# A change to a kernel

A Trainium2 kernel in raw Bass. Each change is traced through the code before it is run; then its result is given, and at the end why.

## The inputs

From the reference program:

~~~python
kernel_name = 'mk_seq_preln_d1_jaxref_r8_9dc5e4'
~~~

The reference program's inputs, by name, type and shape:

~~~text
L0_attn_x: float32 [4, 1024, 128]
L0_attn_Wq: float32 [1024, 128]
L0_attn_Wk: float32 [1024, 128]
L0_attn_Wv: float32 [1024, 128]
L0_attn_Wo: float32 [128, 1024]
L0_attn_bo: float32 [128]
L0_ffn_w_gate: float32 [352, 128]
L0_ffn_w_up: float32 [352, 128]
L0_ffn_w_down: float32 [128, 352]
~~~

## The kernel

This version passes the check below. Parts that the changes do not touch are left out, as marked.

~~~python
import math
from contextlib import ExitStack
import concourse.bass as bass
from concourse import mybir
F32 = mybir.dt.float32
F32R = mybir.dt.float32r
BF16 = mybir.dt.bfloat16
F16 = mybir.dt.float16
U32 = mybir.dt.uint32
ALU = mybir.AluOpType
ACT = mybir.ActivationFunctionType
AX = mybir.AxisListType
P = 128
B, N, DIM = 4, 1024, 128
HEADS, DH = 16, 64
FF = 352
PAIRS = HEADS // 2
NPAIR = B * PAIRS
TILES = B * N // P
TB = N // P
HALF = N // 2
JT = N // P
IT = HALF // P
SLOTS = JT
QB = 16
FFC = [(0, 128), (128, 128), (256, 96)]
SCALE = float(DH) ** -0.5
LN_EPS = 1e-5
SM_EPS = 1e-10
LIFT = 64.0
EPS_LIFTED = SM_EPS * math.exp(SCALE * LIFT)
VC = 2 * DH + 1
OT = 256
LOW_POOL = 6
MAGIC_HALF = 1.5 * 2.0 ** 22
EXPONENT = 0x7F800000
JOBS = [("q0", 0, (0, 1), (0, 2), (0, 2)), ("m", 1, (0, 1), (0, 2), None), ("q1", 1, (0, 3), (0, 4), (0, 4)),
        ("k0", 0, (0, 5), (0, 6), (0, 6)), ("t0", 0, (0, 7), (1, 0), None), ("m", 0, (1, 1), (1, 2), None),
        ("k1", 1, (1, 1), (1, 2), (1, 2)), ("o0", 0, (1, 3), None, (1, 4)), ("t1", 1, (1, 5), (1, 6), None),
        ("h", 0, (1, 7), (2, 0), None), ("w2", 0, (1, 7), (2, 0), None), ("o1", 1, (1, 7), None, (2, 0)),
        ("m", 1, (2, 1), (2, 2), None), ("d", 1, (2, 3), None, (2, 4)), ("w0", 1, (2, 3), (2, 4), None),
        ("v0", 0, (2, 3), (2, 4), (2, 4)), ("x", 0, (2, 7), (3, 0), None), ("n0", 0, (2, 7), (3, 0), (3, 0)),
        ("w1", 0, (2, 7), (3, 0), None), ("v1", 1, (2, 7), (3, 0), (3, 0)), ("g", 0, (3, 1), (3, 2), (3, 2)),
        ("u", 1, (3, 1), None, (3, 2)), ("m", 1, (3, 3), (3, 4), None), ("n1", 0, (3, 3), (3, 4), (3, 4))]
ON_PE, ON_ACT, ON_DVE = 2, 3, 4
AT_H = ((3, 4), (0, 0), (1, 0), (1, 2))
AT_ROOT, AT_STATS, AT_X = (2, 0), (2, 0), ((2, 2), (2, 4), (2, 6), (2, 6))
AT_LN_STATS, AT_LN_MEAN, AT_LN = ((1, 0), (1, 4)), (1, 6), ((2, 2), (2, 4))
AT_W = ((1, 0), (1, 4), (1, 6), (1, 6))
W_QUANT = ((3, AT_W), (3, AT_X), (4, AT_W))
FIRST_FFN = PAIRS + 1
EARLY = (B - 1) * TB
def wait(eng, sem, n):
    if isinstance(n, int) and n <= 0:
        return
    eng.wait_ge(sem, n)
def flags(r):
    first = FIRST_FFN
    return 2 <= r <= NPAIR + 1, 1 <= r <= NPAIR, r < NPAIR, first <= r < first + EARLY, first < r <= first + EARLY
def runs(r, n):
    prev, cur, nxt, ffn_x, ffn_h = flags(r)
    name = JOBS[n][0][0]
    if name in "qkv":
        return nxt
    if name in "to":
        return prev
    if name in "xgu":
        return ffn_x
    if name in "hd":
        return ffn_h
    if name == "n":
        return r < B - 1
    if name == "w":
        return r == W_QUANT[int(JOBS[n][0][1])][0]
    return cur if JOBS[n][ON_PE][0] < 3 else nxt
def job_before(r, n):
    for back in range(2):
        if r - back < 0:
            return None
        for m in reversed(range(n if back == 0 else len(JOBS))):
            if JOBS[m][1] == JOBS[n][1] and runs(r - back, m):
                return m, back
    return None
def job_ready(g, r, n):
    def of(r, last=len(JOBS)):
        return sum(1 for m in range(last) if JOBS[m][1] == JOBS[n][1] and runs(r, m))
    return sum(of(a) for a in range(r)) + of(r) * (g - r) + of(r, n + 1)
def jobs_at(engine, r, k, s):
    return [n for n, job in enumerate(JOBS) if job[engine] == (k, s) and runs(r, n)]
def build(nc, x, wq, wk, wv, wo, bo, w_gate, w_up, w_down, out):
    with ExitStack() as ctx:
        def sb(name, shape, dt=F32):
            return ctx.enter_context(nc.sbuf_tensor(name, shape, dt))
        def psum(name, shape):
            return ctx.enter_context(nc.psum_tensor(name, shape, F32))
        def sem(name):
            return ctx.enter_context(nc.semaphore(name))
        ident = sb("ident", [P, P])
        x2 = sb("x2", [P, B, TB, DIM])
        xT = [sb(f"xT_{part}", [P, B, N], F16) for part in ("high", "low")]
        xn = sb("xn", [P, TB, DIM])
        bo_b = sb("bo_b", [P, DIM])
        eps = sb("ln_eps", [P, TB])
        half = sb("minus_half", [P, TB])
        var_eps = sb("var_eps", [P, TB])
        stats = sb("stats", [P, TB, 6])
        mv = sb("mv", [P, TB, 2])
        rstd = sb("rstd", [P, TB])
        q_hl = [sb(f"q_hl{n}", [P, N], F32R) for n in range(4)]
        q_hm = [sb(f"q_hm{n}", [DH + 2, N], F32R) for n in range(4)]
        k_hh = [sb(f"k_hh{n}", [P, N], F32R) for n in range(4)]
        k_l1 = [sb(f"k_l1{n}", [DH + 2, N], F32R) for n in range(4)]
        w_scale = sb("w_scale", [P, 3, PAIRS])
        pair_scale = sb("pair_scale", [P, 2])
        w_inv = sb("w_inv", [P, 3, PAIRS])
        wT = [sb(f"wT_{part}", [P, 3, PAIRS, P], F16) for part in ("high", "low")]
        wo_s = sb("wo_s", [P, PAIRS, DIM])
        v = [sb(f"v{n}", [P, JT, 2, VC + 1], F16) for n in range(2)]
        probs = [sb(f"probs{n}", [P, JT, HALF]) for n in range(2)]
        p_low = [sb(f"p_low{n}", [P, JT, HALF], F16) for n in range(2)]
        w_raw = probs[0][:, 0:6, :].rearrange("p a (b d) -> p (a b) d", d=DIM).rearrange("p (m a) d -> p m a d", m=3)
        negm = [sb(f"negm{n}", [P, IT]) for n in range(2)]
        mhl = sb("mhl", [P, 2, IT])
        m_row = [sb(f"m_row{n}", [2 * IT, P]) for n in range(2)]
        den = sb("den", [P, 2, 2])
        rden = sb("rden", [P, 2, 2])
        oscl = [sb(f"oscl{n}", [P, 2, 2 * DH]) for n in range(2)]
        o_n = [sb(f"o_n{n}", [P, TB, 2 * DH]) for n in range(2)]
        oT = sb("oT", [P, N])
        st = [psum(f"st{n}", [P, HALF]) for n in range(2)]
        sm = psum("sm", [P, 2, 512])
        ob = [psum(f"ob{n}", [P, 512]) for n in range(2)]
        mb = [psum(f"mb{n}", [P, 512]) for n in range(2)]
        s_x = [sem(f"x_loaded{b}") for b in range(B)]
        s_c = sem("consts_loaded")
        s_id = sem("ident_made")
        s_hf = sem("ln_consts_made")
        s_wl = [sem(f"{w}_loaded") for w in ("wq", "wk", "wv", "wo")]
        s_vs = sem("w_scale_step")
        s_ws = [sem(f"{w}_scaled") for w in ("wq", "wk", "wv", "wo")]
        s_ps = sem("pair_scale_made")
        s_wt = sem("w_turned")
        s_wh = sem("wT_high_made")
        s_we = sem("wT_low_made")
        s_init = sem("ones_made")
        s_dl = sem("ln_step")
        s_rs = sem("rstd_step")
        s_xn = sem("xn_made")
        s_xt = sem("xn_turned")
        s_xh = sem("xT_high_made")
        s_xe = sem("xT_low_made")
        s_hi = sem("hi_made")
        s_lo = sem("lo_made")
        s_dq = sem("q_hi_doubled")
        s_dk = sem("k_hi_doubled")
        s_vh = sem("v_high_made")
        s_ob = sem("o_taken")
        s_v = sem("v_made")
        s_lp = sem("p_low_by_pool")
        s_ld = sem("p_low_by_dve")
        s_st = sem("scores_t_ready")
        s_ex = sem("exp_done")
        s_sm = sem("scores_ready")
        s_mx = sem("max_taken")
        s_nm = sem("negmax_step")
        s_mr = sem("max_row_made")
        s_md = [sem(f"max_rows_placed{n}") for n in range(2)]
        s_pv = sem("pv_done")
        s_on = sem("o_normalised")
        s_nr = sem("norm_step")
        s_ot = sem("oT_made")
        s_x2 = sem("x2_added")
        s_bo = sem("bias_added")
        mb_ready = [sem(f"mb_ready{n}") for n in range(2)]
        s_out = sem("out_written")
        ffn = Ffn(nc, sb, sem, st, [sm[:, n, :] for n in range(2)], ob, mb, probs, xn,
                  (stats, mv, var_eps, rstd), (eps, half))
        def output_of(g, q, k, bank):
            back = 1 if bank == 0 else 2
            pq, pk = (q, k - back) if k >= back else (1 - q, k + 4 - back)
            return 2 * (4 * (g - 1) + k - back) + bank, pq, pk // 2, (pk % 2) * IT + 2 * bank
        def taken(m, g):
            name, unit = JOBS[m][0], JOBS[m][ON_PE][0]
            c = int(name[1:] or 0)
            if name[0] in "qk":
                return s_lo, 8 * g + (0 if name[0] == "q" else 4) + 2 * c + 2
            if name[0] == "v":
                return s_v, 2 * g + c + 1
            if name[0] == "t":
                return s_ot, 2 * (g - 2) + c + 1
            if name[0] == "o":
                return s_x2, 2 * (g - 2) + c + 1
            if name[0] == "n":
                return s_xe, 2 * (g + 1) + c + 1
            if name[0] == "w":
                return ffn.s_we, c + 1
            if name in ffn.taken:
                return ffn.taken[name], g - FIRST_FFN + (name in "xgu")
            return s_mr, 4 * (g - 1) + unit + 2
        def scale_of(name, h):
            m = "qk".index(name[0])
            return pair_scale[h * DH:(h + 1) * DH, m:m + 1]
        def low_part(eng, b, j, n):
            p = probs[b][:, j:j + n, :].rearrange("p j i -> p (j i)")
            return eng.tensor_tensor(p_low[b][:, j:j + n, :].rearrange("p j i -> p (j i)"), p,
                                     p.bitcast(BF16)[:, 1::2], ALU.subtract)
        def scale_w(eng, m):
            eng.tensor_tensor(w_raw[:, m, :, :], w_raw[:, m, :, :],
                              w_inv[:, m, :].unsqueeze(2).to_broadcast([P, PAIRS, DIM]), ALU.mult).then_inc(s_ws[m], 1)
        x_t = x.rearrange("b (t p) d -> p b t d", p=P)
        out_t = out.rearrange("b (t p) d -> p (b t) d", p=P)
        block = ctx.enter_context(nc.Block())
        def rounds(eng, body):
            def alone(r):
                body(r, r, (r + 1) % 2)
            for r in range(5):
                alone(r)
            with eng.Fori(2, FIRST_FFN // 2) as i:
                body(2 * i + 1, 5, 0)
                body(2 * i + 2, 6, 1)
            for r in range(FIRST_FFN, FIRST_FFN + 2):
                alone(r)
            with eng.Fori(FIRST_FFN // 2 + 1, NPAIR // 2 - 1) as i:
                body(2 * i + 1, FIRST_FFN + 2, 0)
                body(2 * i + 2, FIRST_FFN + 3, 1)
            for r in range(NPAIR - 1, NPAIR + 2):
                alone(r)
        @block.sync
        def _(sp):
            sp.dma_start(x2[:, 0, :, :], x_t[:, 0, :, :]).then_inc(s_x[0], 16)
            for m, w in enumerate((wq, wk, wv)):
                sp.dma_start(w_raw[:, m, :, :], w.rearrange("(a p) d -> p a d", p=P)).then_inc(s_wl[m], 16)
            sp.dma_start(bo_b[:, :], bo.partition_broadcast(P)).then_inc(s_c, 16)
            sp.dma_start(wo_s[:, :, :], wo.rearrange("a p d -> p a d")).then_inc(s_wl[3], 16)
# ... lines 235 to 237 left out
            def round_(g, r, q):
                prev, cur, nxt, ffn_x, ffn_h = flags(r)
                def place_max(k):
                    head, half = (k + 1) // 2 % 2, (k + 1) % 2
                    n, u = 2 * (q if k < 3 else 1 - q) + head, (k + 1) % 2
                    wait(sp, s_mr, 4 * (g - 1) + k + 2)
                    for part in range(2):
                        sp.dma_start(q_hm[n][DH + part:DH + part + 1, half * HALF:(half + 1) * HALF].bitcast(F32)
                                     .rearrange("a (t i) -> a t i", t=IT), m_row[u][part * IT:(part + 1) * IT, :]
                                     ).then_inc(s_md[u], 16)
                if cur:
                    place_max(0)
                if nxt:
                    n = 2 * (1 - q)
                    wait(sp, s_hi, 8 * g + 4)
                    for h in range(2):
                        sp.dma_start(q_hm[n + h][0:DH, :].bitcast(F32), q_hl[n + h][0:DH, :].bitcast(F32)).then_inc(s_dq, 16)
                if cur:
                    place_max(1)
                if nxt:
                    wait(sp, s_hi, 8 * g + 8)
                    for h in range(2):
                        sp.dma_start(k_hh[n + h][DH:P, :].bitcast(F32), k_hh[n + h][0:DH, :].bitcast(F32)).then_inc(s_dk, 16)
                if cur:
                    place_max(2)
                if ffn_h:
# ... lines 264 to 269 left out
        def _(pool):
# ... lines 271 to 278 left out
            def root(b):
                pool.wait_ge(s_dl, 3 * b + 3)
                pool.tensor_tensor(var_eps[:, :], mv[:, :, 1], eps[:, :], ALU.add).then_inc(s_rs, 1)
                pool.wait_ge(s_rs, 2 * b + 1)
                pool.tensor_tensor(rstd[:, :], var_eps[:, :], half[:, :], ALU.pow).then_inc(s_rs, 1)
            def bias(b):
                pool.wait_ge(s_xn, 2 * (b + 1))
                pool.tensor_tensor(x2[:, b, :, :], x2[:, b, :, :],
                                   bo_b[:, :].unsqueeze(1).to_broadcast([P, TB, DIM]), ALU.add).then_inc(s_bo, 1)
# ... lines 288 to 295 left out
            def round_(g, r, q):
                prev, cur, nxt, ffn_x, ffn_h = flags(r)
                for k in range(4):
                    for s in range(SLOTS):
                        if cur and s % 2 and s < LOW_POOL:
                            wait(pool, s_ex, 32 * (g - 1) + 8 * k + s + 1)
                            low_part(pool, k % 2, s - 1, 2).then_inc(s_lp, 1)
                        if s == 2 and (prev if k < 2 else cur):
                            join(g, q, k, 1)
                        if s == 6 and (prev if k < 1 else cur):
                            join(g, q, k, 0)
                        if ffn_x and (k, s) == AT_ROOT:
# ... lines 308 to 312 left out
            def join(g, q, k, bank):
                at, pq, head, t = output_of(g, q, k, bank)
                o = oscl[bank][:, :, :]
                wait(pool, s_ob, at + 1)
                pool.tensor_tensor(o_n[pq][:, t:t + 2, head * DH:(head + 1) * DH], o[:, :, 0:DH],
                                   o[:, :, DH:2 * DH], ALU.add).then_inc(s_on, 1)
# ... lines 319 to 321 left out
        def _(pe):
            pe.wait_ge(s_id, 2)
            def turn_x(bank, b, c):
                pe.wait_ge(s_xn, 2 * b + c + 1)
                for t in range(4):
                    last = pe.transpose(bank[:, t * P:(t + 1) * P], xn[:, 4 * c + t, :], ident[:, :])
                return last
# ... lines 329 to 341 left out
            def of_pair(w, m, g):
                return w[:, m, bass.ds(g % PAIRS, 1), :].rearrange("p a n -> p (a n)")
            def of_batch(x, g, at, n):
                return x[:, bass.ds(g // PAIRS, 1), at:at + n].rearrange("p a n -> p (a n)")
# ... lines 346 to 381 left out
            def round_(g, r, q):
                prev, cur, nxt, ffn_x, ffn_h = flags(r)
                for k in range(4):
                    head, half = k // 2, k % 2
                    unit = 4 * (g - 1) + k
                    def scores(s):
                        n = 2 * q + 1 if k < 2 else 2 * (1 - q)
                        if k == 2 and s == 0:
                            wait(pe, s_lo, 8 * (g + 1))
                            wait(pe, s_dk, 32 * (g + 1))
                        if s % 2 == 0:
                            wait(pe, s_mx, 4 * (unit + 2) + s // 2)
                        t = half * IT + s // 2
                        pe.matmul(sm[:, s % 2, :], q_hl[n][:, t * P:(t + 1) * P],
                                  k_hh[n][:, (s % 2) * 512:(s % 2 + 1) * 512], start=True, stop=True
                                  ).then_inc(s_sm, 1)
                    for s in range(SLOTS):
                        slot = 8 * k + s
                        has_max = cur if k < 2 else nxt
                        if has_max and s % 2:
                            scores(s)
                        if cur:
                            n = 2 * q + head
                            if slot == 0:
# ... lines 406 to 411 left out
                            pe.matmul(st[s % 2][:, :], k_l1[n][:, s * P:(s + 1) * P],
                                      q_hm[n][:, half * HALF:(half + 1) * HALF], start=False, stop=True
                                      ).then_inc(s_st, 1)
                        if prev if k == 0 else cur:
                            pq, ph = (1 - q, 1) if k == 0 else (q, (k - 1) // 2)
                            bank, low, t = s // 4, s // 2 % 2, 2 * (s // 4) + s % 2
                            if s % 4 == 0:
                                wait(pe, s_ob, 2 * (unit - 1) + bank - 1)
                            if k == 1 and s == 0:
                                wait(pe, s_v, 2 * g)
                            for j in range(JT):
                                if s == 0 and j == 0:
                                    wait(pe, s_ex, 8 * unit - 1)
                                if s == 0 and j == JT - 1:
                                    wait(pe, s_ex, 8 * unit)
                                if s == 2 and j == 0:
                                    wait(pe, s_lp, LOW_POOL // 2 * unit)
                                if s == 2 and j == LOW_POOL:
                                    wait(pe, s_ld, (JT - LOW_POOL) * unit)
                                if low:
                                    p = p_low[1 - k % 2][:, j, t * P:(t + 1) * P]
# ... lines 433 to 435 left out
                                last = pe.matmul(ob[bank][:, o:o + VC], p, v[pq][:, j, ph, 0:VC],
                                                 start=(j == 0 and s % 4 == 0), stop=(j == JT - 1 and low == 1),
                                                 skip_group_check=True)
                            if s % 4 == 3:
# ... lines 440 to 442 left out
                        for n in jobs_at(ON_PE, r, k, s):
                            job(JOBS[n][0], g, r, q, n)
                if r == B - 2:
                    pe.wait_ge(s_xe, 2 * B)
                if r == W_QUANT[2][0]:
                    pe.wait_ge(ffn.s_we, 3)
            rounds(pe, round_)
            ffn.tensor(pe, ident)
        @block.scalar
        def _(act):
            def high_x(b, c, bank):
                nc.scalar.activation(xT[0][:, b, c * HALF:(c + 1) * HALF], bank[:, :], ACT.Copy).then_inc(s_xh, 1)
            for c in range(2):
                act.wait_ge(s_xt, c + 1)
                high_x(0, c, mb[c])
            act.wait_ge(s_vs, 6)
            for a in range(PAIRS):
                last = nc.scalar.activation(w_raw[:, 1, a, :], w_raw[:, 1, a, :], ACT.Copy, scale=w_inv[:, 1, a:a + 1])
            last.then_inc(s_ws[1], 1)
            for n in range(6):
                act.wait_ge(s_wt, n + 1)
                nc.scalar.activation(wT[0][:, n // 2, n % 2 * 4:n % 2 * 4 + 4, :].rearrange("p a n -> p (a n)"),
                                     (st + ob + mb)[n][:, :], ACT.Copy).then_inc(s_wh, 1)
            def take(name, g, r, q, m):
                bank, c = mb[JOBS[m][1]], int(name[1:] or 0)
                cols = slice(c * HALF, (c + 1) * HALF)
                ready = job_ready(g, r, m)
                if name[0] in "qk":
                    if name == "q0":
                        wait(act, s_ps, g + 1)
                    wait(act, mb_ready[JOBS[m][1]], ready)
                    for h in range(2):
                        dst = (q_hl if name[0] == "q" else k_hh)[2 * (1 - q) + h]
                        nc.scalar.activation(dst[0:DH, cols], bank[h * DH:(h + 1) * DH, :], ACT.Copy,
                                             scale=scale_of(name, h)).then_inc(s_hi, 1)
                elif name[0] == "t":
                    wait(act, mb_ready[JOBS[m][1]], ready)
                    nc.scalar.activation(oT[:, cols], bank[:, :], ACT.Copy).then_inc(s_ot, 1)
                elif name[0] == "v":
                    wait(act, mb_ready[JOBS[m][1]], ready)
                    nc.scalar.activation(v[1 - q][:, 4 * c:4 * c + 4, :, 0:DH],
                                         bank[:, :].rearrange("p (t h d) -> p t h d", t=4, h=2), ACT.Copy).then_inc(s_vh, 1)
                elif name[0] == "n":
                    wait(act, mb_ready[JOBS[m][1]], ready)
                    high_x(r + 1, c, bank)
                elif name[0] == "w":
                    wait(act, mb_ready[JOBS[m][1]], ready)
                    ffn.take_weights(bank, c)
                elif name in "xgh":
                    wait(act, mb_ready[JOBS[m][1]], ready)
                    ffn.take_scalar(name, bank)
                elif name[0] == "m":
                    wait(act, mb_ready[JOBS[m][1]], ready)
                    nc.scalar.activation(m_row[(JOBS[m][ON_PE][0] + 1) % 2][:, :], bank[0:2 * IT, 0:P], ACT.Copy
                                         ).then_inc(s_mr, 1)
            def round_(g, r, q):
                prev, cur, nxt, ffn_x, ffn_h = flags(r)
                for k in range(4):
                    unit = 4 * (g - 1) + k
                    for s in range(SLOTS):
                        for n in jobs_at(ON_ACT, r, k, s):
                            take(JOBS[n][0], g, r, q, n)
                        if cur:
                            wait(act, s_st, 32 * (g - 1) + 8 * k + s + 1)
                            if s == 0:
                                wait(act, s_pv, 2 * (unit - 1))
                            nc.scalar.activation(probs[k % 2][:, s, :], st[s % 2][:, :], ACT.Exp, scale=SCALE
                                                 ).then_inc(s_ex, 1)
                        if s == 2 and (prev if k < 2 else cur):
                            scaled(g, q, k, 1)
                        if s == 6 and (prev if k < 1 else cur):
                            scaled(g, q, k, 0)
            def scaled(g, q, k, bank):
                at = output_of(g, q, k, bank)[0]
                wait(act, s_nr, 2 * at + 2)
                wait(act, s_on, at - 1)
                for t in range(2):
                    last = nc.scalar.activation(oscl[bank][:, t, :], ob[bank][:, t * OT:t * OT + 2 * DH], ACT.Copy,
                                                scale=rden[:, bank, t:t + 1])
                last.then_inc(s_ob, 1)
            rounds(act, round_)
            ffn.scalar(act)
        @block.vector
        def _(dve):
            def ln_stats(b, c):
                if c == 0:
                    dve.wait_ge(s_x[b], 16)
                    wait(dve, s_dl, 3 * b)
                for t in range(4 * c, 4 * c + 4):
                    last = nc.vector.bn_stats(stats[:, t, :], x2[:, b, t, :])
                last.then_inc(s_dl, 1)
            def ln_mean(b):
                dve.wait_ge(s_dl, 3 * b + 2)
                wait(dve, s_xn, 2 * b)
                for t in range(TB):
                    last = nc.vector.bn_aggr(mv[:, t, :], stats[:, t, :])
                last.then_inc(s_dl, 1)
            def ln(b, c):
                if c == 0:
                    dve.wait_ge(s_rs, 2 * b + 2)
                    wait(dve, s_xe, 2 * b)
                for t in range(4 * c, 4 * c + 4):
                    last = nc.vector.tensor_scalar(xn[:, t, :], x2[:, b, t, :], mv[:, t, 0:1], rstd[:, t:t + 1],
                                                   ALU.subtract, ALU.mult)
                last.then_inc(s_xn, 1)
            def low_x(b, c, bank):
                high = xT[0][:, b, c * HALF:(c + 1) * HALF]
                dve.wait_ge(s_xh, 2 * b + c + 1)
                nc.vector.tensor_tensor(xT[1][:, b, c * HALF:(c + 1) * HALF], bank[:, :], high, ALU.subtract
                                        ).then_inc(s_xe, 1)
            ln_stats(0, 0)
            ln_stats(0, 1)
            ln_mean(0)
            for m in range(3):
                dve.wait_ge(s_wl[m], 16)
                nc.vector.tensor_reduce(w_inv[:, m, :], w_raw[:, m, :, :], AX.X, ALU.max, apply_absolute_value=True
                                        ).then_inc(s_vs, 1)
            dve.wait_ge(s_vs, 3)
            nc.vector.tensor_scalar(w_inv[:, :, :], w_inv[:, :, :], 2.0 ** -100, None, ALU.max).then_inc(s_vs, 1)
            dve.wait_ge(s_vs, 4)
            nc.vector.tensor_scalar(w_scale[:, :, :].bitcast(U32), w_inv[:, :, :].bitcast(U32), EXPONENT, None,
                                    ALU.bitwise_and).then_inc(s_vs, 1)
            dve.wait_ge(s_vs, 5)
            nc.vector.reciprocal(w_inv[:, :, :], w_scale[:, :, :]).then_inc(s_vs, 1)
            dve.wait_ge(s_vs, 6)
            scale_w(nc.vector, 0)
            ln(0, 0)
            ln(0, 1)
            for n in range(6):
                if n == 2:
                    for c in range(2):
                        low_x(0, c, mb[c])
                dve.wait_ge(s_wh, n + 1)
                cols = slice(n % 2 * 4, n % 2 * 4 + 4)
                nc.vector.tensor_tensor(wT[1][:, n // 2, cols, :].rearrange("p a n -> p (a n)"), (st + ob + mb)[n][:, :],
                                        wT[0][:, n // 2, cols, :].rearrange("p a n -> p (a n)"), ALU.subtract
                                        ).then_inc(s_we, 1)
            for n in range(4):
                nc.vector.memset(k_l1[n][DH:DH + 2, :].bitcast(F32), 1.0).then_inc(s_init, 1)
            for n in range(2):
                nc.vector.memset(v[n][:, :, :, 2 * DH:VC], 1.0).then_inc(s_init, 1)
            def take(name, g, r, q, m):
                bank, c = mb[JOBS[m][1]], int(name[1:] or 0)
                cols = slice(c * HALF, (c + 1) * HALF)
                if name[0] in "qk":
                    for h in range(2):
                        n = 2 * (1 - q) + h
                        hi = (q_hl if name[0] == "q" else k_hh)[n][0:DH, cols]
                        lo = q_hl[n][DH:P, cols] if name[0] == "q" else k_l1[n][0:DH, cols]
                        wait(dve, s_hi, 8 * g + (0 if name[0] == "q" else 4) + 2 * c + h + 1)
                        nc.vector.scalar_tensor_tensor(out=lo, in0=bank[h * DH:(h + 1) * DH, :], scalar=scale_of(name, h),
                                                       in1=hi.bitcast(F32), op0=ALU.mult, op1=ALU.subtract).then_inc(s_lo, 1)
                elif name[0] == "v":
                    part = v[1 - q][:, 4 * c:4 * c + 4, :, :]
                    wait(dve, s_vh, 2 * g + c + 1)
                    nc.vector.tensor_tensor(part[:, :, :, DH:2 * DH], bank[:, :].rearrange("p (t h d) -> p t h d", t=4, h=2),
                                            part[:, :, :, 0:DH], ALU.subtract).then_inc(s_v, 1)
                elif name[0] == "n":
                    low_x(r + 1, c, bank)
                elif name in "gud":
                    wait(dve, mb_ready[JOBS[m][1]], job_ready(g, r, m))
                    ffn.take_vector(dve, name, bank, x2, g)
                elif name[0] == "o":
                    dst = x2[:, bass.ds((g - 2) // PAIRS, 1), 4 * c:4 * c + 4, :].rearrange("p a t d -> p (a t d)")
                    wait(dve, mb_ready[JOBS[m][1]], job_ready(g, r, m))
                    if r <= 2 or r == FIRST_FFN:
                        dve.wait_ge(s_bo, 1 if r <= 2 else B)
                    wait(dve, s_x2, 2 * (g - 2) + c)
                    nc.vector.tensor_tensor(dst, dst, bank[:, :], ALU.add).then_inc(s_x2, 1)
            def sums(g, q, k, bank):
                at = output_of(g, q, k, bank)[0]
                wait(dve, s_pv, at + 1)
                nc.vector.tensor_scalar(den[:, bank, :], ob[bank][:, 2 * DH:2 * DH + OT + 1:OT], EPS_LIFTED, None, ALU.add
                                        ).then_inc(s_nr, 1)
                wait(dve, s_nr, 2 * at + 1)
                nc.vector.reciprocal(rden[:, bank, :], den[:, bank, :]).then_inc(s_nr, 1)
            def low(unit, b, j):
                wait(dve, s_ex, 8 * unit + j + 1)
                low_part(dve, b, j, 1).then_inc(s_ld, 1)
            def round_(g, r, q):
                prev, cur, nxt, ffn_x, ffn_h = flags(r)
                if nxt:
                    wait(dve, s_lo, 8 * g)
                    scale = w_scale[:, 0:2, bass.ds(g % PAIRS, 1)].rearrange("p m a -> p (m a)")
                    nc.vector.tensor_tensor(pair_scale[:, :], scale, scale, ALU.max).then_inc(s_ps, 1)
                for k in range(4):
                    unit = 4 * (g - 1) + k
                    for s in range(SLOTS):
                        has_max = cur if k < 2 else nxt
                        if has_max and s % 2:
                            wait(dve, s_sm, 8 * (unit + 2) + s + 1)
                            nc.vector.tensor_reduce(negm[k % 2][:, s // 2:s // 2 + 1], sm[:, :, :].rearrange("p a n -> p (a n)"),
                                                    AX.X, ALU.max, negate=True).then_inc(s_mx, 1)
                        if has_max and s == SLOTS - 1:
                            wait(dve, s_mx, 4 * (unit + 3))
                            nc.vector.tensor_scalar(mhl[:, 0, :].bitcast(F32R), negm[k % 2][:, :], LIFT, None, ALU.add
                                                    ).then_inc(s_nm, 1)
                            wait(dve, s_nm, 2 * (unit + 2) + 1)
                            nc.vector.scalar_tensor_tensor(out=mhl[:, 1, :], in0=negm[k % 2][:, :], scalar=LIFT, in1=mhl[:, 0, :],
                                                           op0=ALU.add, op1=ALU.subtract).then_inc(s_nm, 1)
                        if s == 0 and (prev if k == 0 else cur):
                            low(unit - 1, 1 - k % 2, JT - 1)
                        if cur and LOW_POOL < s:
                            low(unit, k % 2, s - 1)
                        if s == 1 and (prev if k < 2 else cur):
                            sums(g, q, k, 1)
                        if s == 5 and (prev if k < 1 else cur):
                            sums(g, q, k, 0)
                        for n in jobs_at(ON_DVE, r, k, s):
                            take(JOBS[n][0], g, r, q, n)
                        if r < B - 1:
                            if (k, s) in AT_LN_STATS:
                                ln_stats(r + 1, AT_LN_STATS.index((k, s)))
                            if (k, s) == AT_LN_MEAN:
                                ln_mean(r + 1)
                            if (k, s) in AT_LN:
                                ln(r + 1, AT_LN.index((k, s)))
                        for n, (at, places) in enumerate(W_QUANT):
                            for part, place in enumerate(places):
                                if r == at and (k, s) == place:
                                    ffn.quant_weights(dve, n, part)
                        ffn.beside_vector(dve, x2, g, (k, s), ffn_x, ffn_h)
            rounds(dve, round_)
            ffn.vector(dve, x2, s_pv, s_x2)
class Ffn:
    STEPS = 10
    LATE = (TILES - EARLY) // 2
    def __init__(self, nc, sb, sem, st, sm, ob, mb, probs, xn, ln_small, ln_consts):
        self.nc = nc
        self.gate, self.up, self.turn, self.down = st, sm, ob, mb
        self.wgu = sb("wgu", [P, 6, DIM])
        self.wd = sb("wd", [P, FF])
        self.wguT = sb("wguT", [P, 2, FF])
        self.wdT = sb("wdT", [P, 3, DIM])
        self.eps, self.half = ln_consts
        self.spare = sb("spare", [P, 1])
        w = 3 * DIM
        small = sb("q_small", [P, 3, 24])
        self.small = (small[:, 0, :], small[:, 1, :], small[:, 2, :],
                      sb("qv", [P, w])[:, :], sb("qw", [P, w])[:, :])
        self.st1 = sb("stats1", [P, 6])
        self.mv1 = sb("mv1", [P, 2])
        self.ve1 = sb("var_eps1", [P, 1])
        self.rs1 = sb("rstd1", [P, 1])
        flat, at = xn[:, :, :].rearrange("p t d -> p (t d)"), 2 * FF
        self.th, self.hq = flat[:, 0:FF], flat[:, FF:at]
        self.xq, self.xqT1 = flat[:, at:at + DIM], flat[:, at + DIM:at + 2 * DIM]
        flat = self.wgu[:, :, :].rearrange("p c d -> p (c d)")
        self.ha, self.hT1 = flat[:, 0:FF], flat[:, FF:FF + 3 * P].rearrange("p (c n) -> p c n", c=3)
        nb = N // QB
        big = self.wd[:, 0:3 * nb].rearrange("p (a n) -> p a n", a=3)
        flat = probs[0][:, :, :].rearrange("p a b -> p (a b)")
        self.big = (big[:, 0, :], big[:, 1, :], big[:, 2, :],
                    flat[:, 0:N], flat[:, N:2 * N])
        self.xqT = flat[:, 2 * N:3 * N]
        flat = probs[1][:, :, :].rearrange("p a b -> p (a b)")
        self.sg = flat[:, 0:2 * FF].rearrange("p (t n) -> p t n", t=2)
        self.h = flat[:, N:N + 2 * FF].rearrange("p (t n) -> p t n", t=2)
        self.hT = flat[:, 2 * N:2 * N + 2 * 3 * P].rearrange("p (t c n) -> p t c n", t=2, c=3)
        self.ga = flat[:, 3 * N:3 * N + 2 * FF].rearrange("p (t n) -> p t n", t=2)
        self.xn = xn
        self.xc = [self.xqT[:, n * 2 * P:(n + 1) * 2 * P] for n in range(self.LATE)]
        self.st8, self.mv8, self.ve8, self.rs8 = ln_small
        self.s_wz = sem("w_zeroed")
        self.s_wl = sem("ffn_w_loaded")
        self.s_q = sem("quant_step")
        self.s_we = sem("wT_made")
        self.s_st = sem("ln2_stats_step")
        self.s_rt = sem("ln2_root_step")
        self.s_xn = sem("ln2_done")
        self.s_xqT = sem("xqT1_made")
        self.s_th = sem("tanh_made")
        self.s_ha = sem("gate_taken")
        self.s_hm = sem("hidden_made")
        self.s_hT = sem("hT1_made")
        self.s_fin = sem("tile_final")
        self.taken = {"x": self.s_xqT, "g": self.s_ha, "u": self.s_hm, "h": self.s_hT, "d": self.s_fin}
        self.s_xt = sem("late_x_turned")
        self.s_xe = sem("late_xT_made")
        self.s_gu = sem("late_gate_up_ready")
        self.s_si = sem("late_tanh_made")
        self.s_lg = sem("late_gate_taken")
        self.s_h = sem("late_hidden_made")
        self.s_ht = sem("late_h_turned")
        self.s_he = sem("late_hT_made")
        self.s_dn = sem("late_down_ready")
        self.s_lf = sem("late_tile_final")
    def load(self, sp, w_gate, w_up, w_down):
        sp.wait_ge(self.s_wz, 1)
        for n, w in enumerate((w_gate, w_up)):
            sp.dma_start(self.wgu[:, 3 * n:3 * n + 2, :], w[0:2 * P, :].rearrange("(c p) d -> p c d", p=P)
                         ).then_inc(self.s_wl, 16)
            sp.dma_start(self.wgu[0:FF - 2 * P, 3 * n + 2, :], w[2 * P:FF, :]).then_inc(self.s_wl, 16)
        sp.dma_start(self.wd[:, :], w_down).then_inc(self.s_wl, 16)
    def constants(self, pool):
        pool.memset(self.wgu[:, :, :], 0.0).then_inc(self.s_wz, 1)
    def quant(self, dve, scratch, data, width, at, part=None):
        nc, q = self.nc, self.s_q
        nb = width // QB
        amax, scale, inv = (a[:, 0:nb] for a in scratch[0:3])
        v, w = (a[:, 0:width] for a in scratch[3:5])
        def blocks(a):
            return a.rearrange("p (n k) -> p n k", k=QB)
        def spread(a):
            return a.unsqueeze(2).to_broadcast([P, nb, QB])
        if part in (None, 0):
            nc.vector.tensor_reduce(amax, blocks(data), AX.X, ALU.max, apply_absolute_value=True).then_inc(q, 1)
            dve.wait_ge(q, at + 1)
            nc.vector.tensor_scalar(scale, amax, 1.0 / 6.0, 1e-12, ALU.mult, ALU.max).then_inc(q, 1)
            dve.wait_ge(q, at + 2)
            nc.vector.tensor_scalar(inv, scale, 1.0 + 2.0 ** -23, None, ALU.mult).then_inc(q, 1)
            dve.wait_ge(q, at + 3)
            nc.vector.reciprocal(inv, inv).then_inc(q, 1)
            dve.wait_ge(q, at + 4)
            nc.vector.tensor_tensor(blocks(v), blocks(data), spread(inv), ALU.mult).then_inc(q, 1)
        if part in (None, 1):
            dve.wait_ge(q, at + 5)
            nc.vector.tensor_scalar(w.bitcast(U32), v.bitcast(U32), EXPONENT, None, ALU.bitwise_and).then_inc(q, 1)
            dve.wait_ge(q, at + 6)
            nc.vector.tensor_scalar(w, w, 1.0, MAGIC_HALF, ALU.max, ALU.mult).then_inc(q, 1)
        if part in (None, 2):
            dve.wait_ge(q, at + 7)
            nc.vector.tensor_tensor(v, v, w, ALU.add).then_inc(q, 1)
            dve.wait_ge(q, at + 8)
            nc.vector.tensor_tensor(v, v, w, ALU.subtract).then_inc(q, 1)
        if part in (None, 3):
            dve.wait_ge(q, at + 9)
            nc.vector.tensor_tensor(blocks(data), blocks(v), spread(scale), ALU.mult).then_inc(q, 1)
    def quant_weights(self, dve, n, part):
        if n == 0 and part == 0:
            dve.wait_ge(self.s_wl, 16 * 5)
        if part == 0:
            wait(dve, self.s_q, self.STEPS * n)
        w = self.wd[:, :] if n == 2 else self.wgu[:, 3 * n:3 * n + 3, :].rearrange("p c d -> p (c d)")
        self.quant(dve, self.small, w, FF if n == 2 else 3 * DIM, self.STEPS * n, part)
    def turn_weights(self, pe, bank, n, ident):
        pe.wait_ge(self.s_q, self.STEPS * (n + 1))
        for c, (at, m) in enumerate(FFC):
            if n == 2:
                last = pe.transpose(bank[0:m, c * P:(c + 1) * P], self.wd[:, at:at + m], ident[:, :])
            else:
                last = pe.transpose(bank[:, at:at + m], self.wgu[0:m, 3 * n + c, :], ident[0:m, 0:m])
        return last
    def take_weights(self, bank, n):
        nc = self.nc
        if n == 2:
            for c, (at, m) in enumerate(FFC):
                last = nc.scalar.activation(self.wdT[0:m, c, :], bank[0:m, c * P:(c + 1) * P], ACT.Copy)
        else:
            last = nc.scalar.activation(self.wguT[:, n, :], bank[:, 0:FF], ACT.Copy)
        last.then_inc(self.s_we, 1)
    def tile(self, x2, n):
        return x2[:, :, :, :].rearrange("p b t d -> p (b t) d")[:, bass.ds(n, 1), :].rearrange("p a d -> p (a d)")
    def steps(self, n, hidden):
        return self.STEPS * (3 + hidden) + 2 * self.STEPS * n
    def beside_vector(self, dve, x2, g, here, ffn_x, ffn_h):
        nc = self.nc
        n = g - FIRST_FFN
        for part, place in enumerate(AT_H):
            if here == place and part == 0 and ffn_x:
                dve.wait_ge(self.s_hm, n + 1)
                self.quant(dve, self.small, self.hq[:, :], FF, self.steps(n, True), part)
            elif here == place and part and ffn_h:
                self.quant(dve, self.small, self.hq[:, :], FF, self.steps(n - 1, True), part)
        if ffn_x:
            x = self.tile(x2, n)
            if here == AT_STATS:
                nc.vector.bn_stats(self.st1[:, :], x).then_inc(self.s_st, 1)
                dve.wait_ge(self.s_st, 2 * n + 1)
                nc.vector.memset(self.spare[:, :], 0.0)
                nc.vector.bn_aggr(self.mv1[:, :], self.st1[:, :]).then_inc(self.s_st, 1)
            if here == AT_X[0]:
                dve.wait_ge(self.s_rt, 2 * n + 2)
                nc.vector.tensor_scalar(self.xq[:, :], x, self.mv1[:, 0:1], self.rs1[:, :], ALU.subtract, ALU.mult
                                        ).then_inc(self.s_xn, 1)
                dve.wait_ge(self.s_xn, n + 1)
            for part, place in enumerate(AT_X):
                if here == place:
                    self.quant(dve, self.small, self.xq[:, :], DIM, self.steps(n, False), part)
    def root(self, pool, g):
        n = g - FIRST_FFN
        pool.wait_ge(self.s_st, 2 * n + 2)
        pool.tensor_tensor(self.ve1[:, :], self.mv1[:, 1:2], self.eps[:, 0:1], ALU.add).then_inc(self.s_rt, 1)
        pool.wait_ge(self.s_rt, 2 * n + 1)
        pool.tensor_tensor(self.rs1[:, :], self.ve1[:, :], self.half[:, 0:1], ALU.pow).then_inc(self.s_rt, 1)
    def job(self, pe, name, bank, g, ident):
        n = g - FIRST_FFN
        if name == "x":
            pe.wait_ge(self.s_q, self.steps(n, False) + self.STEPS)
            return pe.transpose(bank[:, 0:P], self.xq[:, :], ident[:, :])
        if name in "gu":
            if name == "g":
                pe.wait_ge(self.s_xqT, n + 1)
            return pe.matmul(bank[:, 0:FF], self.xqT1[:, :], self.wguT[:, int(name == "u"), :], start=True, stop=True)
        if name == "h":
            pe.wait_ge(self.s_q, self.steps(n - 1, True) + self.STEPS)
            for c, (at, m) in enumerate(FFC):
                last = pe.transpose(bank[0:m, c * P:(c + 1) * P], self.hq[:, at:at + m], ident[:, :])
            return last
        pe.wait_ge(self.s_hT, n)
        for c, (at, m) in enumerate(FFC):
            last = pe.matmul(bank[:, 0:DIM], self.hT1[0:m, c, :], self.wdT[0:m, c, :], start=(c == 0), stop=(c == 2))
        return last
    def take_scalar(self, name, bank):
        nc = self.nc
        if name == "x":
            nc.scalar.activation(self.xqT1[:, :], bank[:, 0:P], ACT.Copy).then_inc(self.s_xqT, 1)
        elif name == "g":
            nc.scalar.activation(self.th[:, :], bank[:, 0:FF], ACT.Tanh, scale=0.5).then_inc(self.s_th, 1)
        else:
            m = FFC[2][1]
            nc.scalar.activation(self.hT1[:, 0:2, :].rearrange("p c n -> p (c n)"), bank[:, 0:2 * P], ACT.Copy)
            nc.scalar.activation(self.hT1[0:m, 2, :], bank[0:m, 2 * P:3 * P], ACT.Copy).then_inc(self.s_hT, 1)
    def take_vector(self, dve, name, bank, x2, g):
# ... lines 857 to 866 left out
        else:
            x = self.tile(x2, n - 1)
            nc.vector.tensor_tensor(x, x, bank[:, 0:DIM], ALU.add).then_inc(self.s_fin, 1)
    def store(self, sp, out_t, s_out, x2, g):
        n = g - FIRST_FFN
        sp.wait_ge(self.s_fin, n)
        sp.dma_start(out_t[:, bass.ds(n - 1, 1), :].rearrange("p a d -> p (a d)"), self.tile(x2, n - 1)
                     ).then_inc(s_out, 16)
    def sync(self, sp, out_t, s_out, x2):
        for i in range(self.LATE):
            sp.wait_ge(self.s_lf, 2 * i + 2)
            sp.dma_start(out_t[:, EARLY + 2 * i:EARLY + 2 * i + 2, :], x2[:, B - 1, 2 * i:2 * i + 2, :]).then_inc(s_out, 16)
        sp.wait_ge(s_out, 16 * (EARLY + self.LATE))
    def gpsimd(self, pool):
        steps = 2 * EARLY
        pool.wait_ge(self.s_st, steps + 2)
        pool.tensor_tensor(self.ve8[:, :], self.mv8[:, :, 1], self.eps[:, :], ALU.add).then_inc(self.s_rt, 1)
        pool.wait_ge(self.s_rt, steps + 1)
        pool.tensor_tensor(self.rs8[:, :], self.ve8[:, :], self.half[:, :], ALU.pow).then_inc(self.s_rt, 1)
    def late_steps(self, i):
        return self.STEPS * (3 + 2 * EARLY + 2 + i)
# ... lines 888 to 893 left out
        def gate_up(i):
            pe.wait_ge(self.s_xe, i // 2 + 1)
            for t in range(2):
                wait(pe, self.s_h, 2 * (i - 1) + t + 1)
                x_t = self.xc[i][:, t * P:(t + 1) * P]
                pe.matmul(self.gate[t][:, 0:FF], x_t, self.wguT[:, 0, :], start=True, stop=True)
                pe.matmul(self.up[t][:, 0:FF], x_t, self.wguT[:, 1, :], start=True, stop=True).then_inc(self.s_gu, 1)
# ... lines 901 to 923 left out
        def tanh(i):
            for t in range(2):
                act.wait_ge(self.s_gu, 2 * i + t + 1)
                wait(act, self.s_lg, 2 * i)
                nc.scalar.activation(self.sg[:, t, :], self.gate[t][:, 0:FF], ACT.Tanh, scale=0.5).then_inc(self.s_si, 1)
# ... lines 929 to 956 left out
        def add(i):
            for t in range(2):
                dve.wait_ge(self.s_dn, 2 * i + t + 1)
                dst = x[:, 2 * i + t, :]
                nc.vector.tensor_tensor(dst, dst, self.down[t][:, 0:DIM], ALU.add).then_inc(self.s_lf, 1)
# ... lines 962 to 976 left out
def kernel(L0_attn_x, L0_attn_Wq, L0_attn_Wk, L0_attn_Wv, L0_attn_Wo, L0_attn_bo, L0_ffn_w_gate, L0_ffn_w_up,
# ... lines 978 to 993 left out
    aps = [nc.dram_tensor(n, a.shape, mybir.dt.from_np(a.dtype), kind="ExternalInput").ap() for n, a in arrays.items()]
    out = nc.dram_tensor("out", (B, N, DIM), F32, kind="ExternalOutput").ap()
# ... lines 996 to 998 left out
~~~

## The check

Each version is built for the chip and then run in the instruction-level simulator with its race detector on. The run must end, and the outputs must be finite and agree with the reference within bounds. A version can fail by a data race, a semaphore race, a deadlock, NaN or inf, wrong values, a read of memory that it has not written, or a refusal by the build. The simulator fills memory that was never written with NaN and refuses most reads of bytes that still belong to an earlier tile. The race detector takes semaphore waits and drains, with what follows from them, as order. Queue order serves between TensorE's matmuls and transposes, except in the row-tile case below; on another engine it does not order a compute instruction's write after an earlier compute instruction's read, whatever the distance. It also counts as data races, when nothing orders them, two engines on one PSUM bank and 32-partition quadrant, reads included; two matmuls from different row tiles of one tiling mode into one bank and quadrant; and two Pool instructions in which different Q7 cores both read or both write the same 16 partitions, the cores being counted from each operand's start partition. A wait on an engine's compute instruction covers its earlier compute instructions. Most reads of SBUF or PSUM bytes last written under another tensor's name are refused, padding included.

## Change 1, to the kernel above

~~~diff
--- before.py
+++ after.py
@@ -31,7 +31,7 @@
 EPS_LIFTED = SM_EPS * math.exp(SCALE * LIFT)
 VC = 2 * DH + 1
 OT = 256
-LOW_POOL = 6
+LOW_POOL = 8
 MAGIC_HALF = 1.5 * 2.0 ** 22
 EXPONENT = 0x7F800000
 JOBS = [("q0", 0, (0, 1), (0, 2), (0, 2)), ("m", 1, (0, 1), (0, 2), None), ("q1", 1, (0, 3), (0, 4), (0, 4)),
~~~

### Trace

1. The diff has one hunk: `LOW_POOL` goes from 6 to 8. It reaches Pool's guard `s < LOW_POOL`, DVE's guard `LOW_POOL < s`, and three PE expressions: `LOW_POOL // 2 * unit`, `j == LOW_POOL` and `(JT - LOW_POOL) * unit`. The buffers are `p_low[n]` (8 slots of 512 F16) and `probs[n]`; the semaphores are `s_lp` and `s_ld`. No shape changes.

2. Pool, unit 0 (g=1, k=0). The guard `cur and s % 2 and s < LOW_POOL` now holds for s = 1, 3, 5, 7. The calls `low_part(pool, k % 2, s - 1, 2)` write j = 0-1, 2-3, 4-5 and 6-7 of `p_low[0]`. The last one waits for `s_ex` >= 8 and writes j=6 and j=7. So `s_lp` rises by 4 per unit, where it rose by 3. The slice ends at 8 = JT and is in bounds. Operands are SBUF only, legal for Pool.

3. PE count on `s_lp`: `wait(pe, s_lp, LOW_POOL // 2 * unit)` asks 4*unit. While consuming unit 0 at unit = 1 it asks 4, which Pool reaches at the end of unit 0; a middle trip, unit 20, asks 80 = 20*4. The numbers agree, so every Pool write of the consumed unit is covered from s=2, j=0.

4. Could the longer Pool work close a cycle? In unit k, Pool's slot 6 join of bank 0 needs `s_ob`, which comes from ACT's `scaled` at slot 6, from DVE `sums` at slot 5, and from PE's output matmuls ending at slot 3. Pool's new slot 7 follows that and needs only exp of slot 7. PE's wait on it comes at s=2 of the next unit, before which PE has issued the scores that exp needs. No cycle shows.

5. DVE: `if cur and LOW_POOL < s` is 8 < s with s at most 7, so it never fires; before, it fired at s=7 for j=6. The other call has no `LOW_POOL` in it: `if s == 0 and (prev if k == 0 else cur): low(unit - 1, 1 - k % 2, JT - 1)`. At g=1, k=1, unit = 1, it runs `low(0, 0, 7)`: waits for `s_ex` >= 8, then writes `p_low[0][:, 7]` and increments `s_ld`. The same happens each unit, last included (k=0 with `prev`).

6. Question: does anything order DVE's write of `p_low[0][:, 7]` against Pool's write of j = 6-7? Both wait for the same `s_ex` value 8. The printed DVE stream between them has no wait on `s_lp`, and Pool's has none on `s_ld`. PE waits for `s_lp` >= 4 only at s=2 of unit 1, and DVE's slot 0 call precedes anything that could follow from that. Pool's instruction is issued after waits on `s_ex` and earlier `s_ob`, none of which follow DVE's slot 0 write. These are two engines, and the Trainium skill's architecture page says engines run in parallel and synchronize only through semaphores. The two writes overlap unordered.

7. Question: does PE still wait for DVE's part? `if s == 2 and j == LOW_POOL` sits in `for j in range(JT)`, j = 0..7, so it never matches 8; its value would be 0 anyway. PE then reads `p_low[1 - k % 2][:, 7, ...]` at s=2 and s=3 (low = 1) having waited for `s_lp` only. DVE's write at slot 0 is therefore also unordered with PE's read, a second race on the same bytes.

8. Follow-on: DVE's read of `probs[0][:, 7]` has lost its path through `s_ld` to PE and `s_pv`, by which ACT's rewrite two units later waits (`wait(act, s_pv, 2 * (unit - 1))`). Other DVE work that PE awaits later, such as `s_mx`, may cover it; that does not affect steps 6 and 7.

9. Values: both writers compute the same subtraction from the same probs and would store the same F16 numbers, so finite and correct output is likely in itself. `s_ld` has no printed wait left besides the dead one, so no count goes short and no hang follows. Lines 433 to 435 and 440 to 442 are left out; they follow the low-part selection and come after the `s_lp` wait, and cannot order the Pool write against DVE's.

10. Weighing: the overlapping write pair of Pool and DVE on slot 7 of `p_low[0]` appears in the first unit and does not depend on schedule; the PE read against the DVE write comes next. Deadlock, bounds and build faults close. The forecast is a data race.

Verdict before the run: it fails with a data race (chance of passing: 3 in 100).

### Result

The version failed with a data race.

~~~text
RaceCondition: Single-core race (core 0)
WRITE(p_low0) without proper synchronization with prior op WRITE(p_low0) which is Pool instruction #22, but this WRITE is only synchronized with Pool instructions through #17.
Prior Instruction I-455 :  PL TensorTensor wait:S[exp_done]>=8 out=[dt.float16@p_low0_set+3072:[[4096, 128], [1, 1024]]] in=[dt.float32@probs0_set+3072:[[4096, 128], [1, 1024]], dt.bfloat16@probs0_set+6145:[[8192, 128], [2, 1024]]] op=AluOpType.subtract  update:S[p_low_by_pool]++1
Current Instruction I-11451 : DVE TensorTensor wait:S[exp_done]>=8 out=[dt.float16@p_low0_set+3584:[[4096, 128], [1, 512]]] in=[dt.float32@probs0_set+3584:[[4096, 128], [1, 512]], dt.bfloat16@probs0_set+7169:[[8192, 128], [2, 512]]] op=AluOpType.subtract  update:S[p_low_by_dve]++1
  Fil
~~~

## Trying a fix

Step 6 found it. Pool's I-455 writes 1024 elements of `p_low0` from +3072, slots 6-7; DVE's I-11451 writes 512 from +3584, slot 7. Both wait for `exp_done` >= 8; DVE is synchronized only through Pool #17, not #22. The unguarded slot-0 call must yield that slot.

~~~diff
--- before.py
+++ after.py
@@ -641,5 +641,5 @@
                             nc.vector.scalar_tensor_tensor(out=mhl[:, 1, :], in0=negm[k % 2][:, :], scalar=LIFT, in1=mhl[:, 0, :],
                                                            op0=ALU.add, op1=ALU.subtract).then_inc(s_nm, 1)
-                        if s == 0 and (prev if k == 0 else cur):
+                        if LOW_POOL < JT and s == 0 and (prev if k == 0 else cur):
                             low(unit - 1, 1 - k % 2, JT - 1)
                         if cur and LOW_POOL < s:
~~~

With `LOW_POOL` equal to `JT`, DVE writes no low part, so Pool is the only writer. PE's wait for `s_lp` >= 4*unit covers all eight slots, and `s_pv` carries Pool's reads to ACT's rewrite. The dead `s_ld` wait is harmless. The remaining risk is an ordering that rested on DVE's `s_ex` waits or PE's `s_ld` wait, perhaps in left-out lines; the `s_sm`, `s_mx`, `s_pv` and `s_ob` chains appear to replace it. Chance of passing: 88 in 100.

The patched version passed the check.

The run confirms that the single edit suffices in the simulator; the patched version was not run on a chip. It cures the fault: slot 7 has one writer, and no wait was added. It gives up the sharing of this work with DVE, as the change intended. `s_ld` is never incremented now, and PE's wait under `j == LOW_POOL` could be deleted. The pass does not show which chain replaces DVE's lost `s_ex` waits. The forecast guessed that left-out lines might rest on them.

## Why change 1 failed

The deciding rule is in the check: two engines' accesses to the same bytes, at least one of them a write, need order through semaphore waits or drains. A shared producer's count gives none between its two waiters. The architecture page agrees that engines synchronize only through semaphores. Before the change the split protected these lines: Pool wrote j = 0 to 5 and DVE wrote 6 and 7. Chip harm is unclear: both engines subtract the same inputs and would likely store equal values.

The trace in hindsight. The forecast was right. Steps 5 and 6 decided it.

Step 7 is false in "having waited for `s_lp` only": PE also waits for `s_ex` at 8 * `unit`. Its "therefore also unordered" is too wide for unit 1: it holds for the read at s=2, but before the read at s=3 `scores(2)` waits for `s_mx` >= 13, DVE's slot 1 reduction, which follows the slot 0 write; the call for even s is not printed. Step 8 admits `s_mx` for `probs` only, and step 10 repeats the read race without this limit. Step 6 names earlier `s_ob` waits on Pool, but in unit 0 both of Pool's `join` guards are false, so there are none; its conclusion holds. Step 7 also omits the low reads at s = 6 and 7. Step 9 guesses at left-out lines.

The message does not settle PE's read. In the patched version that question is gone, because DVE no longer writes slot 7 and PE's `s_lp` wait covers Pool's write.

To carry over. When a constant that divides slots between two engines changes, list every writer of each slot at the new value, including calls with a hard-coded index such as `JT - 1` that never test the constant.
